# A change to a kernel

A Trainium2 kernel in Tile for eight cores. Each change is traced through the code before it is run; then its result is given, and at the end why.

## The inputs

From the reference program:

~~~python
kernel_name = 'mk_vit_tower_d1_tok_img256_4c2545'
~~~

The reference program's inputs, by name, type and shape, before any split over the cores:

~~~text
x: bfloat16 [16, 3, 512, 512]
L0_tok_W: bfloat16 [256, 768]
L0_tok_b: bfloat16 [256]
L0_attn_w_qkv: bfloat16 [256, 768]
L0_attn_w_out: bfloat16 [256, 256]
L0_attn_b_out: bfloat16 [256]
L0_attn_kan_a: bfloat16 [256]
L0_attn_kan_b: bfloat16 [256]
L0_ffn_sW1: bfloat16 [256, 256]
L0_ffn_sb1: bfloat16 [256]
L0_ffn_sW2: bfloat16 [256, 128]
L0_ffn_sb2: bfloat16 [128]
L0_ffn_sW3: bfloat16 [128, 256]
L0_ffn_sb3: bfloat16 [256]
L0_ffn_eW1: bfloat16 [4, 256, 128]
L0_ffn_eb1: bfloat16 [4, 128]
L0_ffn_eW2: bfloat16 [4, 128, 64]
L0_ffn_eb2: bfloat16 [4, 64]
L0_ffn_eW3: bfloat16 [4, 64, 256]
L0_ffn_eb3: bfloat16 [4, 256]
L0_ffn_gW: bfloat16 [256, 4]
L0_ffn_gb: bfloat16 [4]
~~~

## The kernel

This version passes the check below. Parts that the changes do not touch are left out, as marked.

~~~python
import itertools
from collections import deque
import numpy as np
# ... lines 4 to 13 stand in the diff
PSUM = bass.MemoryType.PSUM
NTOK = 1024
CW = 512
CSC = 65536.0 / (4.0 * np.pi)
WSC = 16.0
MR = 1.5 * 2.0**23 * 2048.0
SINSC = float(2.0 * np.pi / 65536.0 * (1.0 - 1e-6))
PSC = 32.0 ** -0.5
# ... lines 22 to 24 left out
def _consts():
    ru = np.zeros((128, 4, 2, 128), np.float32)
    rv = np.zeros((128, 4, 64), np.float32)
    for j in range(4):
# ... lines 29 to 39 left out
        for c in range(64):
            rv[64, j, c] = -1538.0 if (c % 8) < 4 else -1536.0
    rr = np.zeros((128, 2, 32), np.float32)
# ... lines 43 to 45 left out
    mask = np.zeros((128, 4, 8), np.float32)
    for p in range(128):
        mask[p, p // 32, :] = 1.0
    rep = np.zeros((16, 2, 128), np.float32)
    for i in range(16):
        for t in range(2):
            for g in range(4):
                rep[i, t, g * 32 + t * 16 + i] = 1.0
    ident = np.zeros((128, 2, 256), np.float32)
    for p in range(128):
        ident[p, 0, p] = 1.0
        ident[p, 1, 128 + p] = 1.0
# ... lines 58 to 64 stand in the diff
        if p >= 64:
            mag[0, 2, p] = 3074.0
    isl = np.zeros((128, 1), np.float32)
    for p in range(128):
        isl[p] = 1.0 if 32 <= p < 64 else 0.0
    tri = np.tile((np.arange(4)[None, :] < np.arange(4)[:, None]).astype(np.float32).reshape(1, 16), (128, 4))
# ... lines 71 to 77 stand in the diff
class K:
    def __init__(self, tc, ins, out, dev):
        self.tc, self.nc, self.ins, self.out, self.dev = tc, tc.nc, ins, out, dev
        self.lag = deque()
    def pa(self):
# ... lines 83 to 88 stand in the diff
                self.lag.popleft()()
    def setup(self):
        nc, ins, C = self.nc, self.ins, self.const
        cs = _consts()
        shapes = dict(ident=BF16, mag=F16, ru=F16, rv=F16, rr=BF16, mask=F32, rep=BF16, sel=BF16)
        self.t = t = {n: C.tile(list(cs[n].shape), d, name="c_" + n) for n, d in shapes.items()}
        def table(n, eng):
            eng.dma_start(out=t[n][:], in_=nc.inline_tensor(cs[n], name="tab_" + n)[:, :])
        with self.tc.sbuf_pool(name="wtmp", bufs=1) as W:
            wn = W.tile([128, 2, 768], BF16, name="wn")
            wq = W.tile([128, 2, 768], BF16, name="wq")
# ... lines 100 to 106 stand in the diff
            table("mag", nc.scalar)
            table("ru", nc.scalar)
            table("rv", nc.scalar)
            ab = W.tile([16, 2, 8, 2], BF16, name="ab")
            for n, k in enumerate(("L0_attn_kan_a", "L0_attn_kan_b")):
                nc.sync.dma_start(out=ab[:, n, :, :].rearrange("p q r -> p (q r)"),
# ... lines 113 to 119 stand in the diff
            self.ones256 = C.tile([128, 128], BF16, name="ones256")
            nc.vector.memset(self.ones256[:], 1.0 / 256.0)
            self.ones32 = C.tile([128, 32], BF16, name="ones32")
# ... lines 123 to 129 stand in the diff
            self.lncs = C.tile([128, 1], F32, name="lncs")
            nc.vector.memset(self.lncs[:], float(np.log(CSC / WSC)))
            self.wq = C.tile([128, 2, 256], F16, name="wq")
            self.wkd = C.tile([128, 2, 4, 2, 2, 32], F16, name="wkd")
            self.wk = C.tile([128, 2, 256], F16, name="wk")
            self.wv = C.tile([128, 2, 256], F16, name="wv")
            self.wks = C.tile([128, 2, 2, 4, 3, 4, 8], F16, name="wks")
            nc.vector.memset(self.wks[:], 0.0)
            warm = W.tile([128, 512], BF16, name="warm")
            nc.vector.memset(warm[:], 0.0)
# ... lines 140 to 146 stand in the diff
            idn = self.id3[:, 0, 0:128]
            for q in range(4):
                ps = self.pd()
                pb = ps[:].bitcast(BF16).rearrange("p (x t f) -> p x t f", x=4, t=2)
                for x in range(4):
# ... lines 152 to 159 stand in the diff
                        self.wkd[:, et, :, :, m, :].rearrange("p h j d -> p (h j) d"),
                        wq[:, et, 256:512].rearrange("p (h d) -> p h d", d=32), WSC)
                for tt in range(2):
                    for x in range(2):
                        nc.vector.tensor_scalar_mul(
                            self.wks[:, et, tt, :, x, :, :].rearrange("p s j r -> p j s r"),
                            wq[:, et, 256 + 128 * tt:256 + 128 * tt + 128].rearrange("p (j s r) -> p j s r", j=4, s=4), WSC)
                for tt in range(2):
                    nc.vector.tensor_scalar_mul(
                        self.wk[:, et, 128 * tt:128 * tt + 128].rearrange("p (s j r) -> p j s r", s=4, j=4),
                        wq[:, et, 256 + 128 * tt:256 + 128 * tt + 128].rearrange("p (j s r) -> p j s r", j=4, s=4), -WSC)
            for et in range(2):
                nc.vector.tensor_scalar_mul(self.wv[:, et, :], wq[:, et, 512:768], WSC)
                nc.vector.tensor_scalar_mul(self.wq[:, et, :], wq[:, et, 0:256], WSC)
            self.kan_weights(ab, W)
    def setup2(self):
        nc, ins, C = self.nc, self.ins, self.const
        todo = []
        def vec(name, pat, shape):
            b = C.tile(shape, BF16, name="b_" + name)
# ... lines 180 to 188 left out
        self.wo = wload("wo", ins["L0_attn_w_out"][:, :].rearrange("(t p) k -> p t k", p=128), [128, 2, 256])
# ... lines 190 to 195 left out
        self.sw1 = wload("sw1", ins["L0_ffn_sW1"][:, :].rearrange("(t p) k -> p t k", p=128), [128, 2, 256])
        self.sw2 = wload("sw2", ins["L0_ffn_sW2"][:, :].rearrange("(t p) k -> p t k", p=128), [128, 2, 128])
        self.sw3 = wload("sw3", ins["L0_ffn_sW3"][:, :], [128, 256])
        self.ew1 = C.tile([128, 4, 2, 128], BF16, name="ew1")
        self.ew2 = C.tile([128, 4, 64], BF16, name="ew2")
        self.ew3 = C.tile([128, 2, 256], BF16, name="ew3")
# ... lines 202 to 205 left out
        self.gw = wload("gw", ins["L0_ffn_gW"][:, :].rearrange("(t p) k -> p t k", p=128), [128, 2, 4])
        self.gb = wload("gb", ins["L0_ffn_gb"][:].rearrange("(o k) -> o k", o=1), [1, 4])
        self.b3 = C.tile([5, 256], BF16, name="b3")
# ... lines 209 to 212 left out
    def kan_weights(self, ab, W):
        nc, ins, C = self.nc, self.ins, self.const
        if True:
# ... lines 216 to 230 left out
            ps = self.pd()
            for tA in range(2):
                nc.tensor.matmul(ps[:, 0:16], lhsT=self.t["rep"][:, 128 * tA:128 * tA + 128],
                                 rhs=gc[:, tA, :, :, :].rearrange("p c b q -> p (c b q)"),
                                 start=(tA == 0), stop=(tA == 1))
            self.wT = C.tile([128, 2, 32], BF16, name="wT")
            mk = self.t["mask"][:, 0:32].rearrange("p (g v) -> p g v", g=4)
# ... lines 238 to 272 stand in the diff
        if not have:
            nc.gpsimd.tensor_copy(hb, h)
# ... lines 275 to 281 stand in the diff
            nc.vector.tensor_tensor(hc[:, et, 0:n], h[:, et, :], pm[:, 0:n], ALU.subtract)
            if fast:
                nc.scalar.activation(sq[:, et, 0:n], hc[:, et, 0:n], ACTF.Square)
            else:
                nc.vector.tensor_tensor(sq[:, et, 0:n], hc[:, et, 0:n], hc[:, et, 0:n], ALU.mult)
        for _ in range(3):
# ... lines 288 to 294 stand in the diff
        rs = lv
        if bias is None:
            nc.scalar.activation(rs[:, 0:n], lv[:, 0:n], ACTF.Exp, scale=-0.5)
        else:
            nc.scalar.activation(rs[:, 0:n], lv[:, 0:n], ACTF.Exp, scale=-0.5, bias=bias[:])
        yield
        self.lnout = hc, rs
    def ln1(self, b, c, fast, hb=None):
        nc, wk = self.nc, self.work
        sl = slice(CW * c, CW * c + CW)
        have = hb is not None
        if not have:
            hb = wk.tile([128, 2, CW], BF16, name="hb", bufs=2)
        yield from self.ln(self.h[b][:, :, sl], hb[:], CW, self.lncs, fast, have)
        hc, rs = self.lnout
        xn = wk.tile([128, 2, CW], F16, name="xn", bufs=2)
        for et in range(2):
            nc.vector.tensor_tensor(xn[:, et, :], hc[:, et, :], rs[:], ALU.mult)
        self.xn[b, c] = xn
        yield
    def kproj_direct(self, b, c):
        nc, wk = self.nc, self.work
        sl = slice(CW * c, CW * c + CW)
        xn = self.xn[b, c]
        ck = self.t["mag"][:, 256:352]
        for t in range(2):
# ... lines 321 to 328 stand in the diff
                nc.vector.scalar_tensor_tensor(self.ys[t][0:96, s, sl], y, self.isl[0:96, 0:1], hi[0:96, :], ALU.mult, ALU.subtract)
                yield
    def kproj(self, b, c, fast):
        nc, wk = self.nc, self.work
        sl = slice(CW * c, CW * c + CW)
        xn = self.xn[b, c]
        engs = [nc.sync, nc.gpsimd] if fast else [nc.sync]
        n = 0
# ... lines 337 to 344 stand in the diff
            nc.vector.tensor_scalar(hi[:], y, MR, MR, ALU.add, ALU.subtract)
            nc.vector.tensor_tensor(lo[:], hi[:], y, ALU.subtract)
            ys = self.ys[t]
            for s in range(4):
                for x, q in ((0, hi), (1, lo)):
                    engs[n % len(engs)].dma_start(out=ys[32 * x:32 * x + 32, s, sl], in_=q[32 * s:32 * s + 32, :])
                    n += 1
            yield
    def qv(self, b, c, fast):
        nc = self.nc
        sl = slice(CW * c, CW * c + CW)
        xn = self.xn[b, c]
# ... lines 357 to 363 stand in the diff
                for m in range(2):
                    r = 64 * (j % 2) + 32 * m
                    nc.sync.dma_start(out=self.qz[b][r:r + 32, 4 * t + j, sl], in_=qc[32 * j:32 * j + 32, :])
            yield
        for p2 in range(2):
            ps = self.pd()
# ... lines 370 to 377 stand in the diff
        nc = self.nc
        sl = slice(CW * c, CW * c + CW)
        xn = self.xn[b, c]
        for hp2 in range(2):
            pc = self.pa()
            for i in range(2):
# ... lines 384 to 391 stand in the diff
            yield
    def sin_tile(self, pp, name, bufs):
        o = self.uvp.tile([128, 2, CW], BF16, name=name, bufs=bufs)
        y = pp[:].bitcast(I16).rearrange("p (h n s) -> p h n s", h=2, s=2)[:, :, :, 0]
        self.nc.scalar.activation(o[:], y, ACTF.Sin, scale=SINSC)
        return o
    def kan(self, b):
        nc = self.nc
        ru = self.t["ru"][:].rearrange("p (j k f) -> p j k f", j=4, k=2)
        rv = self.t["rv"][:].rearrange("p (j f) -> p j f", j=4)
        rr = self.t["rr"][:].rearrange("p (s f) -> p s f", s=2)
        def T(P, st, g, jj, m):
            v, u = st["v"], st["u"]
            Tt = self.pd()
            for sp in range(2):
                for k in range(2):
                    q = 64 * sp + 32 * k
                    nc.tensor.matmul(Tt[q:q + 32, :], lhsT=self.wT[:, m, :], rhs=u[sp, k][:, jj, :],
                                     start=True, stop=True, tile_position=(0, q))
            z = self.zp.tile([128, CW], BF16, name="z")
# ... lines 412 to 424 left out
        for c in range(2):
            sl = slice(CW * c, CW * c + CW)
            for hp in range(4):
                t, j0 = hp // 2, 2 * (hp % 2)
                ys = self.ys[t]
                blk = {}
                for g in range(2):
# ... lines 432 to 452 left out
                    self.lag.append(lambda blk=blk, st=st, g=g, hp=hp, sl=sl: R(blk, st, g, hp, sl))
    def attn(self, b):
        nc = self.nc
        def AV(blk, p, kt, t):
            if kt == 0:
                blk["av"] = self.pd()
            av = blk["av"]
            for hl in range(2):
                for jj in range(2):
                    j = 2 * hl + jj
                    h = 4 * t + j
                    nc.tensor.matmul(av[32 * j:32 * j + 32, 0:256], lhsT=self.vt[b][:, kt, 32 * h:32 * h + 32], rhs=p[:, jj, hl, :],
                                     start=(kt == 0), stop=(kt == 7), tile_position=(0, 32 * j), skip_group_check=True)
            for hl in range(2):
                for jj in range(2):
                    j = 2 * hl + jj
                    nc.tensor.matmul(av[32 * j:32 * j + 32, 256:512], lhsT=self.ones32[:], rhs=p[:, jj, hl, :],
                                     start=False, stop=(kt == 7), tile_position=(0, 32 * j), skip_group_check=True)
            if kt == 7:
# ... lines 472 to 482 stand in the diff
                    for hl in range(2):
                        for jj in range(2):
                            for ct in range(4):
                                nc.tensor.matmul(S[32 * ct:32 * ct + 32, 512 * jj + 256 * hl:512 * jj + 256 * hl + 256],
                                                 lhsT=self.kT[b][:, 2 * t + hl, 128 * kt + 32 * ct:128 * kt + 32 * ct + 32],
                                                 rhs=self.qz[b][:, 2 * (2 * t + hl) + jj, qs],
                                                 start=(hl == 0), stop=True, tile_position=(0, 32 * ct), skip_group_check=True)
                    p = self.ptp.tile([128, 2, 2, 256], BF16, name="pt")
                    nc.scalar.activation(p[:].rearrange("p j h q -> p (j h q)"), S[:], ACTF.Exp, scale=PSC)
                    self.pump(2 if len(self.lag) > 1 else 1)
                    self.lag.append(lambda blk=blk, p=p, kt=kt, t=t: AV(blk, p, kt, t))
                    yield
    def ffn(self, b, off, N, fast=False):
        nc, wk = self.nc, self.work
        nt = N // 128
        sl = slice(off, off + N)
        h2 = wk.tile([128, 2, CW], F32, name="h2")
        hb2 = wk.tile([128, 2, CW], BF16, name="hb", bufs=2)
# ... lines 501 to 507 stand in the diff
        hc, rs = self.lnout
        xn = wk.tile([128, 2, CW], BF16, name="xn2")
        for et in range(2):
            nc.vector.tensor_tensor(xn[:, et, 0:N], hc[:, et, 0:N], rs[:, 0:N], ALU.mult)
        yield
        yield
        pg = self.pd()
# ... lines 515 to 521 stand in the diff
        def small(name, shape, d=F32):
            return wk.tile(shape, d, name=name)
        def bc(a):
            return a[:].rearrange("p (n o) -> p n o", o=1).to_broadcast([128, nt, 4])
        mx = small("mx", [128, nt])
        V.tensor_reduce(mx[:], g3, AX.X, ALU.max)
        ex = small("ex", [128, nt, 4])
        V.tensor_tensor(ex[:], g3, bc(mx), ALU.subtract)
        yield
        nc.scalar.activation(ex[:], ex[:], ACTF.Exp)
        sm = small("sm", [128, nt])
        V.tensor_reduce(sm[:], ex[:], AX.X, ALU.add)
        V.reciprocal(sm[:], sm[:])
        pr = small("pr", [128, nt, 4])
        V.tensor_tensor(pr[:], ex[:], bc(sm), ALU.mult)
        cnt = small("cnt", [128, nt, 4])
        gt = small("gt", [128, 4 * nt, 4])
        eq = small("eq", [128, 4 * nt, 4])
        for n in range(nt):
# ... lines 541 to 544 left out
        tri = self.t["mask"][:, 33:97].rearrange("p (n e) -> p n e", e=4)[:, 0:4 * nt, :]
        V.tensor_tensor(eq[:], eq[:], tri, ALU.mult)
        V.tensor_tensor(gt[:], gt[:], eq[:], ALU.add)
        V.tensor_reduce(cnt[:].rearrange("p n e -> p (n e)"), gt[:], AX.X, ALU.add)
        V.tensor_scalar(cnt[:], cnt[:], 1.5, None, ALU.is_lt)
        V.tensor_reduce(mx[:], pr[:], AX.X, ALU.max)
        V.tensor_tensor(pr[:], pr[:], bc(mx), ALU.subtract)
        yield
        yield
        nc.scalar.activation(pr[:], pr[:], ACTF.Exp)
        yield "PRE"
        V.tensor_tensor(pr[:], pr[:], cnt[:], ALU.mult)
        V.tensor_reduce(sm[:], pr[:], AX.X, ALU.add)
        V.reciprocal(sm[:], sm[:])
        wt = small("wtt", [128, nt, 5], BF16)
        nc.gpsimd.memset(wt[:], 1.0)
        V.tensor_tensor(wt[:, :, 0:4], pr[:], bc(sm), ALU.mult)
        yield
        pt = self.pd()
        ptb = pt[:].bitcast(BF16)
# ... lines 565 to 584 stand in the diff
            else:
                V.tensor_scalar(e1[:, 0:N], pe1[:, 0:N], self.eb1[:, e:e + 1], 0.0, ALU.add, ALU.max)
            e1s.append(e1)
            yield
# ... lines 589 to 595 stand in the diff
        for r in range(2):
# ... lines 597 to 603 stand in the diff
            nc.tensor.matmul(pw[:, 0:N], lhsT=self.t["sel"][:, 128 * r:128 * r + 128], rhs=wT[:, 0:N], start=True, stop=True)
            V.tensor_tensor(g2[:, r, 0:N], pw[:, 0:N], e2[:, 0:N], ALU.mult)
            yield
        yield
# ... lines 608 to 622 stand in the diff
                nc.scalar.copy(dst, ps[:].rearrange("p (i f) -> p i f", i=2))
            else:
                V.tensor_copy(dst, ps[:].rearrange("p (i f) -> p i f", i=2))
            yield
    def exp_table(self):
        self.nc.scalar.preload_act_table_set("natural_log_exp_and_others")
    def drive(self, main, fillers, rate):
        acc, n = 0.0, 0
        pending = list(fillers)
        for _ in main:
            n += 1
            acc += rate
            while acc >= 1.0:
                acc -= 1.0
                for f in pending:
                    if f[0] <= n:
                        try:
                            next(f[1])
                        except StopIteration:
                            pending.remove(f)
                        break
# ... lines 644 to 649 stand in the diff
            if x == mark:
                return
    def flush(self):
        while self.lag:
            self.pump()
    def run(self):
# ... lines 656 to 658 left out
        with (P("const", 1) as self.const, P("pers", 1) as pers, P("big", 2) as self.big,
              Q("psa", 2) as self.psa, Q("psd", 4) as self.psd):
            self.xt, self.xn = {}, {}
            t8 = lambda n: pers.tile([128, 4, NTOK], BF16, name=n)
            self.h = [pers.tile([128, 2, NTOK], F32, name=f"h{b}") for b in range(2)]
            self.vt = [pers.tile([128, 8, 256], BF16, name=f"vt{b}") for b in range(2)]
# ... lines 665 to 670 stand in the diff
                  tc.manual_schedule(engines={mybir.EngineType.PE, mybir.EngineType.Activation})):
                run = lambda *gs: [None for g in gs for _ in g]
                ch = itertools.chain
                self.exp_table()
# ... lines 675 to 722 stand in the diff
    body(tc, ins, outs[0])
~~~

## The check

Each version is built for the chip and then run in the instruction-level simulator with its race detector on. The run must end, and the outputs must be finite and agree with the reference within bounds. A version can fail by a data race, a semaphore race, a deadlock, NaN or inf, wrong values, a read of memory that it has not written, or a refusal by the build. The simulator fills memory that was never written with NaN and refuses most reads of bytes that still belong to an earlier tile. Tile gives a tile its slot at its first write; tiles of one tag take their slots in the order in which the code first writes them, while other ready work may be reordered; a deadlock over slots is found when the kernel is built.

## Change 1, to the kernel above

~~~diff
--- before.py
+++ after.py
@@ -4,10 +4,12 @@
 import ml_dtypes
 import concourse.tile as tile
 from concourse import bass, mybir
+from concourse.kernels.custom_comms.mesh import tile_mesh_allgather_device
 F32 = mybir.dt.float32
 BF16 = mybir.dt.bfloat16
 F16 = mybir.dt.float16
 I16 = mybir.dt.int16
+I32 = mybir.dt.int32
 ACTF = mybir.ActivationFunctionType
 ALU = mybir.AluOpType
 AX = mybir.AxisListType
@@ -58,7 +60,8 @@
     sel = np.zeros((5, 2, 128), np.float32)
     for e in range(4):
         sel[e, e // 2, (e % 2) * 64:(e % 2) * 64 + 64] = 1.0
-    mag = np.full((1, 3, 128), 3072.0, np.float32)
+    mag = np.zeros((128, 3, 128), np.float32)
+    mag[0] = 3072.0
     for p in range(128):
         if (p // 32) % 2 == 0:
             mag[0, 1, p] = 3076.0
@@ -71,7 +74,7 @@
     mask = np.concatenate([mask.reshape(128, 32), isl, tri], axis=1)
     h = np.float16
     bf = ml_dtypes.bfloat16
-    return dict(ident=ident.reshape(128, 512).astype(bf), mag=mag.reshape(1, 384).astype(h),
+    return dict(ident=ident.reshape(128, 512).astype(bf), mag=mag.reshape(128, 384).astype(h),
                 ru=ru.reshape(128, 1024).astype(h), rv=rv.reshape(128, 256).astype(h), rr=rr.reshape(128, 64).astype(bf),
                 mask=mask.astype(np.float32), rep=rep.reshape(16, 256).astype(bf),
                 sel=sel.reshape(5, 256).astype(bf))
@@ -83,6 +86,11 @@
         return self.psa.tile([128, 1024], F32, name="pa")
     def pd(self):
         return self.psd.tile([128, 512], F32, name="pd")
+    def mm(self, out, lhsT, rhs, start, stop):
+        for ct in range(lhsT.shape[-1] // 32):
+            c = slice(32 * ct, 32 * ct + 32)
+            self.nc.tensor.matmul(out[c], lhsT=lhsT[:, c], rhs=rhs, start=start, stop=stop,
+                                  tile_position=(0, 32 * ct), skip_group_check=True)
     def pump(self, n=1):
         for _ in range(n):
             if self.lag:
@@ -100,7 +108,7 @@
             tokb = W.tile([128, 2], BF16, name="tokb")
             table("ident", nc.sync)
             nc.scalar.dma_start(out=wn[:], in_=ins["L0_tok_W"][:, :].rearrange("(t p) k -> p t k", p=128))
-            self.load_x(0)
+            self.load_x(0, 0, [nc.sync, nc.scalar])
             with nc.allow_non_contiguous_dma("small bias vectors"):
                 nc.scalar.dma_start(out=tokb[:], in_=ins["L0_tok_b"][:].rearrange("(t p) -> p t", p=128))
             nc.sync.dma_start(out=wq[:], in_=ins["L0_attn_w_qkv"][:, :].rearrange("(t p) k -> p t k", p=128))
@@ -113,7 +121,7 @@
                                   in_=ins[k][:].rearrange("(i w) -> i w", i=16))
             for n in ("rep", "mask", "rr"):
                 table(n, nc.sync)
-            self.load_x(1)
+            self.load_x(0, 1, [nc.sync])
             for q in range(2):
                 nc.gpsimd.memset(self.ys[q][64:96, :, CW:], -8192.0)
             self.id3 = t["ident"][:].rearrange("p (t f) -> p t f", t=2)
@@ -123,7 +131,7 @@
             nc.vector.memset(self.ones32[:], 1.0)
             self.onesr = C.tile([1, 128], BF16, name="onesr")
             nc.vector.memset(self.onesr[:], 1.0)
-            self.row4096 = C.tile([1, 512], F16, name="row4096")
+            self.row4096 = C.tile([128, 512], F16, name="row4096")
             nc.vector.memset(self.row4096[:], 4096.0)
             self.epst = C.tile([128, 1], F32, name="epst")
             nc.vector.memset(self.epst[:], EPS)
@@ -140,7 +148,7 @@
             ps = self.pd()
             for _ in range(9):
                 nc.tensor.matmul(ps[:], lhsT=self.ones256[:], rhs=warm[:], start=True, stop=True)
-            self.wt = C.tile([128, 16, 2, 128], BF16, name="wt")
+            self.wt = C.tile([128, 8, 2, 128], BF16, name="wt")
             nc.vector.memset(self.wt[:, :, :, :].rearrange("p x t f -> p (x t f)")[32:64, :], 0.0)
             self.tokb = C.tile([128, 2], F32, name="f_tokb")
             nc.vector.tensor_copy(self.tokb[:], tokb[:])
@@ -152,8 +160,9 @@
                     for et in range(2):
                         src = wn[:, et, :].rearrange("p (r x) -> p x r", x=16)[:, 4 * q + x, :]
                         nc.tensor.transpose(pb[0:48, x, et, :], src, idn)
-                nc.vector.tensor_copy(self.wt[0:48, 4 * q:4 * q + 4, :, :], pb[0:48, :, :, :])
-                nc.scalar.copy(self.wt[64:112, 4 * q:4 * q + 4, :, :], pb[0:48, :, :, :])
+                p4 = pb.rearrange("p (i o) t f -> p i o t f", o=2)
+                nc.vector.tensor_copy(self.wt[0:48, 2 * q:2 * q + 2, :, :], p4[0:48, :, 0, :, :])
+                nc.scalar.copy(self.wt[64:112, 2 * q:2 * q + 2, :, :], p4[0:48, :, 1, :, :])
             for et in range(2):
                 for m in range(2):
                     nc.vector.tensor_scalar_mul(
@@ -238,35 +247,31 @@
             for m in range(2):
                 src = ps[:, 8 * m:8 * m + 8].rearrange("p (o v) -> p o v", o=1).to_broadcast([128, 4, 8])
                 nc.vector.tensor_tensor(self.wT[:, m, :].rearrange("p (g v) -> p g v", g=4), mk, src, ALU.mult)
-    def load_x(self, b):
-        nc = self.nc
+    def load_x(self, b, c, engs):
         xt = self.big.tile([128, 16, 512], BF16, name="big")
         x = self.ins["x"]
-        for half in range(2):
-            for c in range(3):
-                src = x[b, c, 256 * half:256 * half + 256, :].rearrange("(n y) w -> y n w", y=16)
-                eng = nc.scalar if (half == 1 and b == 0) else nc.sync
-                eng.dma_start(out=xt[64 * half + 16 * c:64 * half + 16 * c + 16, :, :], in_=src)
-        self.xt[b] = xt
-    def embed(self, b, hb=None):
+        n = 0
+        for ch in range(3):
+            src = x[b, ch, 256 * c:256 * c + 256, :].rearrange("(n y) w -> y n w", y=16)
+            for r, w in ((16 * ch, 0), (64 + 16 * ch, 1)):
+                engs[n % len(engs)].dma_start(out=xt[r:r + 16, :, 0:512 - w], in_=src[:, :, w:])
+                n += 1
+            if ch == 0:
+                engs[-1].dma_start(out=xt[48:64, :, :], in_=src)
+        self.xt[b, c] = xt
+    def embed(self, b, c, hb=None):
         nc = self.nc
-        xt = self.xt[b]
+        xt = self.xt[b, c]
+        sl = slice(CW * c, CW * c + CW)
         for et in range(2):
-            ps = [self.pd(), self.pd()]
-            for px in range(16):
-                for half in range(2):
-                    r = slice(64 * half, 64 * half + 48)
-                    nc.tensor.matmul(ps[half][:].rearrange("p (n w) -> p n w", n=16),
-                                     lhsT=self.wt[r, px, et, :],
-                                     rhs=xt[r, :, :].rearrange("p n (w x) -> p n w x", x=16)[:, :, :, px],
-                                     start=(px == 0), stop=(px == 15))
-                if px % 4 == 3:
-                    yield
-            for half in range(2):
-                sl = slice(CW * half, CW * half + CW)
-                nc.vector.tensor_scalar_add(self.h[b][:, et, sl], ps[half][:], self.tokb[:, et:et + 1])
-                if hb is not None:
-                    nc.scalar.activation(hb[half][:, et, :], ps[half][:], ACTF.Identity, bias=self.tokb[:, et:et + 1])
+            ps = self.pd()
+            for i in range(8):
+                self.mm(ps[:].rearrange("p (n w) -> p n w", n=16), self.wt[0:112, i, et, :],
+                        xt[0:112, :, :].rearrange("p n (w x) -> p n w x", x=16)[:, :, :, 2 * i], i == 0, i == 7)
+                yield
+            if hb is not None:
+                nc.scalar.activation(hb[:, et, :], ps[:], ACTF.Identity, bias=self.tokb[:, et:et + 1])
+            nc.vector.tensor_scalar_add(self.h[b][:, et, sl], ps[:], self.tokb[:, et:et + 1])
         yield
     def ln(self, h, hb, n, bias, fast, have=False):
         nc, wk = self.nc, self.work
@@ -275,7 +280,7 @@
             yield
         pm = self.pd()
         for et in range(2):
-            nc.tensor.matmul(pm[:, 0:n], lhsT=self.ones256[:], rhs=hb[:, et, :], start=(et == 0), stop=(et == 1))
+            self.mm(pm[:, 0:n], self.ones256[:], hb[:, et, :], et == 0, et == 1)
         hc = wk.tile([128, 2, CW], F32, name="hc")
         sq = wk.tile([128, 2, CW], BF16, name="sq")
         for et in range(2):
@@ -288,7 +293,7 @@
             yield
         pv = self.pd()
         for et in range(2):
-            nc.tensor.matmul(pv[:, 0:n], lhsT=self.ones256[:], rhs=sq[:, et, 0:n], start=(et == 0), stop=(et == 1))
+            self.mm(pv[:, 0:n], self.ones256[:], sq[:, et, 0:n], et == 0, et == 1)
         yield
         lv = wk.tile([128, CW], F32, name="lv")
         nc.scalar.activation(lv[:, 0:n], pv[:, 0:n], ACTF.Ln, bias=self.epst[:])
@@ -321,8 +326,9 @@
             for s in range(4):
                 ps = self.pd()
                 for et in range(2):
-                    nc.tensor.matmul(ps[0:96, :], lhsT=self.wks[:, et, t, s, :, :, :].rearrange("p x j r -> p (x j r)"), rhs=xn[:, et, :], start=(et == 0), stop=False)
-                nc.tensor.matmul(ps[0:96, :], lhsT=ck, rhs=self.row4096[:], start=False, stop=True)
+                    self.mm(ps[0:96, :], self.wks[:, et, t, s, :, :, :].rearrange("p x j r -> p (x j r)"), xn[:, et, :], et == 0, False)
+                    yield
+                self.mm(ps[0:96, :], ck, self.row4096[:], False, True)
                 y = ps[0:96, :].bitcast(I16).rearrange("p (n s) -> p n s", s=2)[:, :, 0]
                 hi = wk.tile([128, CW], F16, name="hi", bufs=2)
                 nc.vector.tensor_scalar(hi[0:96, :], y, MR, MR, ALU.add, ALU.subtract)
@@ -337,8 +343,9 @@
         for t in range(2):
             ps = self.pd()
             for et in range(2):
-                nc.tensor.matmul(ps[:], lhsT=self.wk[:, et, 128 * t:128 * t + 128], rhs=xn[:, et, :], start=(et == 0), stop=False)
-            nc.tensor.matmul(ps[:], lhsT=self.t["mag"][:, 0:128], rhs=self.row4096[:], start=False, stop=True)
+                self.mm(ps[:], self.wk[:, et, 128 * t:128 * t + 128], xn[:, et, :], et == 0, False)
+                yield
+            self.mm(ps[:], self.t["mag"][:, 0:128], self.row4096[:], False, True)
             y = ps[:].bitcast(I16).rearrange("p (n s) -> p n s", s=2)[:, :, 0]
             hi = wk.tile([128, CW], F16, name="hi", bufs=2)
             lo = wk.tile([128, CW], F16, name="lo", bufs=2)
@@ -357,7 +364,8 @@
         for t in range(2):
             ps = self.pd()
             for et in range(2):
-                nc.tensor.matmul(ps[:], lhsT=self.wq[:, et, 128 * t:128 * t + 128], rhs=xn[:, et, :], start=(et == 0), stop=(et == 1))
+                self.mm(ps[:], self.wq[:, et, 128 * t:128 * t + 128], xn[:, et, :], et == 0, et == 1)
+                yield
             qc = self.work.tile([128, CW], BF16, name="qc", bufs=2)
             nc.vector.tensor_scalar_mul(qc[:], ps[:], 1.0 / CSC)
             for j in range(4):
@@ -370,8 +378,8 @@
             for i in range(2):
                 kt = 2 * p2 + i
                 for et in range(2):
-                    nc.tensor.matmul(ps[:, 256 * i:256 * i + 256], lhsT=xn[:, et, 128 * kt:128 * kt + 128],
-                                     rhs=self.wv[:, et, :], start=(et == 0), stop=(et == 1))
+                    self.mm(ps[:, 256 * i:256 * i + 256], xn[:, et, 128 * kt:128 * kt + 128], self.wv[:, et, :], i == 0 and et == 0, et == 1)
+                yield
             nc.vector.tensor_scalar_mul(self.vt[b][:, 4 * c + 2 * p2:4 * c + 2 * p2 + 2, :], ps[:].rearrange("p (i f) -> p i f", i=2), 1.0 / CSC)
             yield
     def mc(self, b, c):
@@ -384,8 +392,8 @@
                 hp = 2 * hp2 + i
                 o = pc[:, CW * i:CW * i + CW]
                 for et in range(2):
-                    nc.tensor.matmul(o, lhsT=self.wkd[:, et, hp, :, :, :].rearrange("p j m d -> p (j m d)"), rhs=xn[:, et, :], start=(et == 0), stop=False)
-                nc.tensor.matmul(o, lhsT=self.t["mag"][:, 128:256], rhs=self.row4096[:], start=False, stop=True)
+                    self.mm(o, self.wkd[:, et, hp, :, :, :].rearrange("p j m d -> p (j m d)"), xn[:, et, :], et == 0, False)
+                self.mm(o, self.t["mag"][:, 128:256], self.row4096[:], False, True)
             y = pc[:].bitcast(I16).rearrange("p (h n s) -> p h n s", h=2, s=2)[:, :, :, 0]
             nc.scalar.activation(self.kT[b][:, 2 * hp2:2 * hp2 + 2, sl], y, ACTF.Sin, scale=SINSC)
             self.pump()
@@ -472,11 +480,13 @@
                 rc = self.work.tile([128, 256], F32, name="rc")
                 nc.vector.reciprocal(rc[:], av[:, 256:512])
                 nc.vector.tensor_tensor(self.oT[b][:, t, blk["qs"]], av[:, 0:256], rc[:], ALU.mult)
+                nc.vector.tensor_reduce(self.fl[b][:, blk["n"]:blk["n"] + 1], rc[:], AX.X, ALU.max)
+                nc.vector.tensor_reduce(self.fl[b][:, 8 + blk["n"]:9 + blk["n"]], av[:, 256:512], AX.X, ALU.max)
         self.exp_table()
         for qc in range(4):
             qs = slice(256 * qc, 256 * qc + 256)
             for t in range(2):
-                blk = {"qs": qs}
+                blk = {"qs": qs, "n": 2 * qc + t}
                 for kt in range(8):
                     ks = slice(128 * kt, 128 * kt + 128)
                     S = self.pa()
@@ -501,7 +511,8 @@
         for et in range(2):
             ps = self.pd()
             for t in range(2):
-                nc.tensor.matmul(ps[:, 0:N], lhsT=self.wo[:, t, 128 * et:128 * et + 128], rhs=self.oT[b][:, t, sl], start=(t == 0), stop=(t == 1))
+                self.mm(ps[:, 0:N], self.wo[:, t, 128 * et:128 * et + 128], self.oT[b][:, t, sl], t == 0, t == 1)
+                yield
             nc.vector.scalar_tensor_tensor(h2[:, et, 0:N], ps[:, 0:N], self.bout[:, et:et + 1], self.h[b][:, et, sl], ALU.add, ALU.add)
         yield
         yield from self.ln(h2[:, :, 0:N], hb2[:, :, 0:N], N, None, fast)
@@ -515,7 +526,7 @@
         g3 = pg[:, 0:4 * nt].rearrange("p (n e) -> p n e", n=nt)
         for n in range(nt):
             for et in range(2):
-                nc.tensor.matmul(g3[:, n, :], lhsT=xn[:, et, 128 * n:128 * n + 128], rhs=self.gw[:, et, :], start=(et == 0), stop=False)
+                nc.tensor.matmul(g3[:, n, :], lhsT=xn[:, et, n:N:nt], rhs=self.gw[:, et, :], start=(et == 0), stop=False)
             nc.tensor.matmul(g3[:, n, :], lhsT=self.onesr[:], rhs=self.gb[:], start=False, stop=True)
         yield
         V = nc.vector
@@ -565,20 +576,20 @@
         for n in range(nt):
             nc.tensor.transpose(ptb[0:5, 128 * n:128 * n + 128], wt[:, n, :], self.id3[:, 0, 0:128])
         wT = small("wTt", [5, CW], BF16)
-        V.tensor_copy(wT[:, 0:N], ptb[0:5, 0:N])
+        V.tensor_copy(wT[:, 0:N].rearrange("e (p n) -> e n p", n=nt), ptb[0:5, 0:N].rearrange("e (n p) -> e n p", n=nt))
         yield
         s1 = wk.tile([128, 2, CW], BF16, name="s1")
         for q in range(2):
             ps = self.pd()
             for et in range(2):
-                nc.tensor.matmul(ps[:, 0:N], lhsT=self.sw1[:, et, 128 * q:128 * q + 128], rhs=xn[:, et, 0:N], start=(et == 0), stop=(et == 1))
+                self.mm(ps[:, 0:N], self.sw1[:, et, 128 * q:128 * q + 128], xn[:, et, 0:N], et == 0, et == 1)
             V.tensor_scalar(s1[:, q, 0:N], ps[:, 0:N], self.sb1[:, q:q + 1], 0.0, ALU.add, ALU.max)
             yield
         e1s = []
         for e in range(4):
             pe1 = self.pd()
             for et in range(2):
-                nc.tensor.matmul(pe1[:, 0:N], lhsT=self.ew1[:, e, et, :], rhs=xn[:, et, 0:N], start=(et == 0), stop=(et == 1))
+                self.mm(pe1[:, 0:N], self.ew1[:, e, et, :], xn[:, et, 0:N], et == 0, et == 1)
             e1 = wk.tile([128, CW], BF16, name="e1", bufs=4)
             if fast:
                 nc.scalar.activation(e1[:, 0:N], pe1[:, 0:N], ACTF.Relu, bias=self.eb1[:, e:e + 1])
@@ -589,7 +600,7 @@
         s2 = wk.tile([128, CW], BF16, name="s2")
         ps = self.pd()
         for q in range(2):
-            nc.tensor.matmul(ps[:, 0:N], lhsT=self.sw2[:, q, :], rhs=s1[:, q, 0:N], start=(q == 0), stop=(q == 1))
+            self.mm(ps[:, 0:N], self.sw2[:, q, :], s1[:, q, 0:N], q == 0, q == 1)
         V.tensor_scalar(s2[:, 0:N], ps[:, 0:N], self.sb2[:, 0:1], 0.0, ALU.add, ALU.max)
         yield
         g2 = wk.tile([128, 2, CW], BF16, name="g2")
@@ -597,7 +608,9 @@
             pe2 = self.pd()
             for q in range(2):
                 e = 2 * r + q
-                nc.tensor.matmul(pe2[64 * q:64 * q + 64, 0:N], lhsT=self.ew2[:, e, :], rhs=e1s[e][:, 0:N], start=True, stop=True, tile_position=(0, 64 * q))
+                for k in range(2):
+                    nc.tensor.matmul(pe2[64 * q + 32 * k:64 * q + 32 * k + 32, 0:N], lhsT=self.ew2[:, e, 32 * k:32 * k + 32], rhs=e1s[e][:, 0:N],
+                                     start=True, stop=True, tile_position=(0, 64 * q + 32 * k))
             e2 = wk.tile([128, CW], BF16, name="e2")
             V.tensor_scalar(e2[:, 0:N], pe2[:, 0:N], self.eb2[:, r:r + 1], 0.0, ALU.add, ALU.max)
             pw = self.pd()
@@ -608,15 +621,16 @@
         for n2 in range(nt // 2):
             ps = self.pd()
             for i in range(2):
-                n = 2 * n2 + i
-                ts_ = slice(128 * n, 128 * n + 128)
+                ts_ = slice(2 * n2 + i, N, nt)
                 o = ps[:, 256 * i:256 * i + 256]
-                nc.tensor.matmul(o, lhsT=s2[:, ts_], rhs=self.sw3[:], start=True, stop=False)
+                self.mm(o, s2[:, ts_], self.sw3[:], i == 0, False)
                 for r in range(2):
-                    nc.tensor.matmul(o, lhsT=g2[:, r, ts_], rhs=self.ew3[:, r, :], start=False, stop=False)
+                    self.mm(o, g2[:, r, ts_], self.ew3[:, r, :], False, False)
+                yield
                 for et in range(2):
-                    nc.tensor.matmul(o[:, 128 * et:128 * et + 128], lhsT=hb2[:, et, ts_], rhs=self.id3[:, 0, 0:128], start=False, stop=False)
-                nc.tensor.matmul(o, lhsT=wT[:, ts_], rhs=self.b3[:], start=False, stop=True)
+                    self.mm(o[:, 128 * et:128 * et + 128], hb2[:, et, ts_], self.id3[:, 0, 0:128], False, False)
+                nc.tensor.matmul(o, lhsT=wT[:, ts_], rhs=self.b3[:], start=False, stop=True, skip_group_check=True)
+                yield
             r0 = off // 128 + 2 * n2
             dst = self.res[b][:, r0:r0 + 2, :]
             if fast:
@@ -644,6 +658,56 @@
         for f in pending:
             for _ in f[1]:
                 pass
+    def flag(self, b):
+        nc, wk = self.nc, self.work
+        mx = wk.tile([128, 1], F32, name="flm")
+        nc.vector.tensor_reduce(mx[:], self.fl[b][:], AX.X, ALU.max)
+        bad = wk.tile([128, 1], BF16, name="flb")
+        nc.vector.tensor_scalar(bad[:], mx[:], 1e18, None, ALU.is_gt)
+        yield
+        ps = self.pd()
+        nc.tensor.matmul(ps[0:32, 0:1], lhsT=self.ones32[:], rhs=bad[:], start=True, stop=True, tile_position=(0, 0))
+        cnt = wk.tile([1, 1], I32, name="flc")
+        nc.vector.tensor_copy(cnt[:], ps[0:1, 0:1])
+        self.cnt = cnt
+        yield
+    def guard(self, b, chunks):
+        rv = self.nc.values_load(self.cnt[0:1, 0:1], min_val=0, max_val=128)
+        with self.tc.If(rv > 0):
+            self.attn_max(b)
+            for off, N in chunks:
+                for _ in self.ffn(b, off, N):
+                    pass
+    def attn_max(self, b):
+        nc, wk = self.nc, self.work
+        for h in range(8):
+            for qt in range(8):
+                qs = slice(128 * qt, 128 * qt + 128)
+                S = self.pa()
+                for k in range(2):
+                    nc.tensor.matmul(S[:, 512 * k:512 * k + 512], lhsT=self.qz[b][:, h, qs], rhs=self.kT[b][:, h // 2, 512 * k:512 * k + 512], start=True, stop=True)
+                mx = wk.tile([128, 1], F32, name="fmx")
+                nc.vector.tensor_reduce(mx[:], S[:], AX.X, ALU.max)
+                nc.vector.tensor_scalar_mul(mx[:], mx[:], -PSC)
+                p = self.ptp.tile([128, 2, 2, 256], BF16, name="pt")
+                pf = p[:].rearrange("p j h q -> p (j h q)")
+                sm = wk.tile([128, 1], F32, name="fsm")
+                nc.scalar.activation(pf, S[:], ACTF.Exp, scale=PSC, bias=mx[:], accum_out=sm[:])
+                nc.vector.reciprocal(sm[:], sm[:])
+                nc.vector.tensor_scalar_mul(pf, pf, sm[:, 0:1])
+                tp = self.pd()
+                tb = tp[:].bitcast(BF16)
+                for kt in range(8):
+                    nc.tensor.transpose(tb[:, 128 * kt:128 * kt + 128], pf[:, 128 * kt:128 * kt + 128], self.id3[:, 0, 0:128])
+                pT = self.ptp.tile([128, 2, 2, 256], BF16, name="pt")
+                pTf = pT[:].rearrange("p j h q -> p (j h q)")
+                nc.vector.tensor_copy(pTf, tb)
+                o = self.pd()
+                r = slice(32 * (h % 4), 32 * (h % 4) + 32)
+                for kt in range(8):
+                    nc.tensor.matmul(o[r, 0:128], lhsT=self.vt[b][:, kt, 32 * h:32 * h + 32], rhs=pTf[:, 128 * kt:128 * kt + 128],
+                                     start=(kt == 0), stop=(kt == 7), tile_position=(0, r.start))
+                nc.vector.tensor_copy(self.oT[b][r, h // 4, qs], o[r, 0:128])
     def until(self, gen, mark):
         for x in gen:
             yield
@@ -665,6 +729,7 @@
             self.ys = [pers.tile([128, 4, NTOK], F16, name=f"ys{t}") for t in range(2)]
             self.setup()
             self.isl = self.t["mask"][:, 32:33]
+            self.fl = [pers.tile([128, 16], F32, name=f"fl{b}") for b in range(2)]
             self.kT = [t8("kT0"), t8("kT1")]
             self.qz = [pers.tile([128, 8, NTOK], BF16, name="qz0"), None]
             with (P("work", 1) as self.work, P("uvp", 1) as self.uvp, P("zp", 5) as self.zp, P("ptp", 3) as self.ptp,
@@ -675,48 +740,60 @@
                 self.setup2()
                 nc.gpsimd.memset(self.qz[0][:], 0.0)
                 hb0 = [self.work.tile([128, 2, CW], BF16, name="hb", bufs=2) for _ in range(2)]
-                run(self.embed(0, hb0))
+                run(self.embed(0, 0, hb0[0]))
+                self.load_x(1, 0, [nc.sync])
+                a = self.ln1(0, 0, True, hb0[0])
+                for _ in range(4):
+                    next(a)
+                run(self.embed(0, 1, hb0[1]))
+                self.load_x(1, 1, [nc.sync])
+                run(a)
+                kp = self.kproj_direct(0, 0)
+                for _ in range(6):
+                    next(kp)
+                run(self.ln1(0, 1, True, hb0[1]))
+                self.drive(ch(self.mc(0, 0), self.kan(0)),
+                           [(1, kp), (1, self.kproj(0, 1, True)), (6, self.mc(0, 1)), (6, self.embed(1, 0)), (6, self.embed(1, 1)), (6, self.qv(0, 0, False)), (6, self.qv(0, 1, False))], 1.1)
                 qk = self.big.tile([128, 16, 512], BF16, name="big")
                 self.qz[1] = qk[:].rearrange("p (h i) n -> p h (i n)", i=2)
                 nc.gpsimd.memset(self.qz[1], 0.0)
-                run(self.ln1(0, 0, True, hb0[0]))
-                kp = self.kproj_direct(0, 0)
-                next(kp)
-                next(kp)
-                run(self.ln1(0, 1, True, hb0[1]))
-                self.drive(ch(self.mc(0, 0), self.kan(0)),
-                           [(1, kp), (1, self.kproj(0, 1, True)), (6, self.mc(0, 1)), (6, self.qv(0, 0, False)), (6, self.qv(0, 1, False)), (6, self.embed(1))], 0.8)
                 orr = self.big.tile([128, 16, 512], BF16, name="big")
                 orr = orr[:].rearrange("p (i h) (n) -> p i (h n)", i=4)
                 self.oT = [orr[:, i, :].rearrange("p (t n) -> p t n", t=2) for i in range(2)]
                 self.res = [orr[:, 2 + i, :].rearrange("p (n f) -> p n f", n=8) for i in range(2)]
                 f00 = self.ffn(0, 0, 512)
                 self.drive(self.attn(0),
-                           [(1, ch(self.ln1(1, 0, False), self.kproj(1, 0, False), self.qv(1, 0, False),
-                                   self.ln1(1, 1, False), self.kproj(1, 1, False), self.qv(1, 1, False))),
-                            (36, self.until(f00, "PRE"))], 0.8)
-                self.drive(ch(self.mc(1, 0), self.mc(1, 1), self.kan(1)), [(4, f00)], 0.5)
-                self.drive(self.attn(1), [(3, self.ffn(0, 512, 512)), (35, self.ffn(1, 0, 512)), (51, self.ffn(1, 512, 256))], 1.0)
+                           [(1, ch(self.ln1(1, 0, False), self.kproj(1, 0, False), self.ln1(1, 1, False), self.kproj(1, 1, False),
+                                   self.qv(1, 0, False), self.qv(1, 1, False))),
+                            (36, self.until(f00, "PRE"))], 1.1)
+                self.drive(ch(self.mc(1, 0), self.mc(1, 1), self.kan(1)), [(4, f00), (50, self.flag(0))], 0.5)
+                f01 = ch(self.ffn(0, 512, 512), self.act(lambda: self.guard(0, [(0, 512), (512, 512)])),
+                         self.act(lambda: self.send(0, 0, 512)), self.act(lambda: self.send(0, 512, 512)))
+                self.drive(self.attn(1), [(3, f01), (35, self.ffn(1, 0, 512)), (51, self.ffn(1, 512, 256))], 1.4)
                 self.flush()
+                run(self.flag(1))
+                self.guard(1, [(0, 512), (512, 256)])
+                self.send(1, 0, 512)
+                self.send(1, 512, 256)
                 run(self.ffn(1, 768, 256, True))
-            if self.dev:
-                for b in range(2):
-                    nc.sync.dma_start(out=self.out[b, :, :].rearrange("(n p) e -> p n e", p=128), in_=self.res[b])
-            else:
-                self.gather(pers)
-    def gather(self, pers):
+                self.send(1, 768, 256)
+    def act(self, f):
+        f()
+        yield
+    def send(self, b, off, N):
         tc, nc = self.tc, self.nc
+        nt = N // 128
+        src = self.res[b][:, off // 128:off // 128 + nt, :].rearrange("p n e -> p (n e)")
+        if self.dev:
+            nc.sync.dma_start(out=self.out[b, off:off + N, :].rearrange("(p n) e -> p (n e)", n=nt), in_=src)
+            return
         grp = [list(range(8))]
-        for b in range(2):
-            every = nc.dram_tensor(f"every{b}", [8, 128, 8 * 256], BF16)
-            mine = nc.dram_tensor(f"mine{b}", [128, 8 * 256], BF16)
-            nc.sync.dma_start(out=mine[:, :], in_=self.res[b].rearrange("p n e -> p (n e)"))
-            from concourse.kernels.custom_comms.mesh import tile_mesh_allgather_device
-            tile_mesh_allgather_device(tc, every[:, :, :], mine[:, :], replica_groups=grp)
-            for r in range(8):
-                eng = nc.sync if r % 2 == 0 else nc.scalar
-                eng.dma_start(out=self.out[2 * r + b, :, :].rearrange("(n p) e -> p n e", p=128),
-                              in_=every[r, :, :].rearrange("p (n e) -> p n e", n=8))
+        every = nc.dram_tensor(f"every{b}_{off}", [8, 128, nt * 256], BF16)
+        mine = nc.dram_tensor(f"mine{b}_{off}", [128, nt * 256], BF16)
+        nc.sync.dma_start(out=mine[:, :], in_=src)
+        tile_mesh_allgather_device(tc, every[:, :, :], mine[:, :], replica_groups=grp)
+        dst = self.out[:, :, :].rearrange("(r b) t e -> b r t e", b=2)[b, :, off:off + N, :]
+        nc.sync.dma_start(out=dst.rearrange("r (p n) e -> r p (n e)", n=nt), in_=every[:, :, :])
 def body(tc, ins, out, dev=False):
     K(tc, ins, out, dev).run()
 def kernel(tc, ins, outs):
~~~

### Trace

1. Hunks in order.
- Imports: the allgather at module level, `I32`.
- `mag` becomes 128 rows, zero except row 0; `row4096` 128 rows.
- New `mm`: one matmul per 32 columns of `lhsT`, that is 32 output partitions, `tile_position=(0, 32 * ct)`.
- `load_x(b, c, engs)`: one `big` tile per half image; `wt` shrinks from 16 to 8 entries; `embed(b, c)` contracts 112 rows.
- `ln`, `kproj_direct`, `kproj`, `qv`, `mc`, `ffn`: `mm`, and in `kproj_direct`, `kproj`, `qv` and `ffn` new yields, so `psd` tiles stay open across yields.
- `attn`: writes `fl`. `ffn`: token order strided by `nt`.
- New `flag`, `guard`, `attn_max`, `act`, `send`; the run order and the rates change; `gather` goes.

2. `mag`. Does K=128 change the sum? Rows 1 to 127 of `mag` are 0.0, `row4096` is memset on all 128 rows, so the product is still row 0 of `mag` times 4096 (3072·4096 = 1.5·2^23 where it holds 3072), added last. `table` copies the full 128 by 384. Values unchanged.

3. `load_x`. With ch=0: rows 0-15 get columns 0..511, rows 64-79 get `src[:, :, 1:]` into columns 0..510, rows 48-63 get `src` again. ch=2 fills rows 32-47 and 96-111. Rows 0..111 are all written. Is column 511 of rows 64-111, never written, read? `2 * i` with i=7 and w=31 gives 496+14 = 510. It is not. Rows 112-127 lie outside `xt[0:112]`.

4. `wt`. Rows 32-63 are zeroed, then rows 0-47 and 64-111 are copied over. Rows 48-63 stay 0 against finite pixels. `p4[..., 0, ...]` at q, i is pixel 4q+2i, into entry 2q+i; o=1 is pixel 4q+2i+1, matching the one-column shift. The sum covers all 16 pixel columns.

5. `mm` and written bits. The Trainium skill's PSUM page says a first matmul clears bits over the bank in the quadrants it writes. Each ct owns one quadrant, so four starts do not disturb each other. In `qv`, start is `i == 0 and et == 0`; for i=1, columns 256-511 have clear bits, so et=0 overwrites and et=1 adds. In the `ffn` tail, start is only at i=0: `hb2` adds onto columns already written by `s2`; i=1 finds clear bits. The K=5 matmul `lhsT=wT[:, ts_]` adds across all four quadrants, whose bits are set. Sound.

6. Row tiles. Do matmuls of different row positions meet in one bank? `mm` always uses row 0 and contracts 112 or 128 rows; the K=5 matmul starts at row 0 too, so it shares row group 0 with the others. No separate row tile appears.

7. Token order. `xn[:, et, n:N:nt]` puts token p·nt+n on partition p. `wT` is stored through `"e (p n) -> e n p"` from `"e (n p) -> e n p"`, so column p·nt+n holds that token's weights. The tail uses `slice(2 * n2 + i, N, nt)`: N=512, nt=4, start 3 gives 128 columns. `res` row off//128+2·n2+i holds n. `send` writes `"(p n) e -> p (n e)"`; out row 2r+b follows from `"(r b) t e -> b r t e"`. All consistent; for N=256, nt=2 the same.

8. `big`, two slots. First writes: x(0,0), x(0,1), x(1,0), x(1,1), qk, orr. x(1,0) is loaded after `embed(0, 0)` has been issued, x(1,1) after `embed(0, 1)`. Both `embed(1, *)` are drained by the first drive, and only afterwards comes the qk memset; orr is first written by `attn(0)`. No cycle. Also `qv(1, *)` comes after that memset in the code.

9. `psd`, four slots with PE in code order. `drive` advances only the first eligible filler until it ends, so at most one filler holds a tile open. The old `embed` held two across yields beside `kan`; the new ones hold one. In `attn`, `av` plus one filler tile is two. `a` suspended after four `next` may hold `pv`, whose reader is a later ACT instruction; `embed(0, 1)` takes two more. That is three at most. No deadlock found.

10. Does splitting yields let `kan` read `ys` before `kproj_direct` writes it? Each s now costs three yields. `for _ in range(6): next(kp)` completes s=0 and s=1, as two `next` did. In the drive at 1.1, s=2 completes after 3 filler steps, s=3 after 6 (n=6), t=1 after 18 (n=17), `kproj(0, 1)` after 24 (n=22). `mc(0, 0)` takes n=1,2. The reading and yielding lines of `kan` are left out. Threshold `(50, self.flag(0))` after four `mc` yields suggests at least three yields per g; with four, g=1 begins after n=6, exactly when s=3 is done, and hp=2 after n=18. This is tight, and stays open as a risk of reading unwritten bytes.

11. `xn` has two slots. In the second drive `xn(1, 0)` and `xn(1, 1)` are both held until `mc(1, *)`; all users of `xn(0, *)` finish in the first drive. Good.

12. `fl`. `blk["n"]` runs 0..7, so columns 0..15 are all written. `flag(0)` comes at n≥50, after `mc` and `kan` have pumped the last AV; `flag(1)` follows `flush()`. Every count `values_load` reads is a whole 0..128 in int32.

13. `guard(0)` inside the attn(1) drive. Does the conditional body capture lagged work? Neither `attn_max` nor the printed `ffn` calls `pump`, so no AV lands inside the If. `pt` has three slots: one p is lagged, plus `p` and `pT`, three. `psd`: `av`, `tp`, `o`, three. `kT[0]`, `qz[0]`, `vt[0]`, `h[0]` have no later writer. `ffn(1, 0, 512)` has not begun, as f01 is first in the list, so the single-slot work tags are free. `self.lnout` is set and read inside one ffn.

14. `send`. Five gathers instead of two, each with its own `every` and `mine` names, outside the If, so every core issues all of them. `send(0, ...)` follows `guard(0)` in one chain, `send(1, ...)` follows `guard(1)`. The helper's semaphores are not printed; the Trainium skill does not say how they are reused. The old code called it twice in succession.

15. Operands. `tensor_reduce` reads one PSUM input into fp32 SBUF; `cnt` is a VectorE PSUM read; GpSimd touches no PSUM in the additions. SBUF: `wt` drops 4096 bytes per partition; the additions are tiny.

16. Weighing. No certain fault appears. Open risks are the yield count of `kan` against step 10 (unwritten read), and the If with gathers amid manual scheduling. The riskiest new access is `xt[0:112]` with its shifted rows, closed by the 48-63 load and by the maximum column 510. A pass is forecast.

Verdict before the run: it passes the check (chance of passing: 66 in 100).

### Result

The version deadlocked.

~~~text
concourse.bass_interp.DeadlockException: Deadlock detected!
Tile pt_7592 (needed by I-7585, BassTileConditionalBlock from kernel.py::676) is waiting for a slot of tag 'pt' (without tag= or offset=, a tile's tag is its name) of pool 'ptp' (bufs=3); only 1 of that tag's slots is held (by pt_7560), but this control-flow block can't start until as many are free as its body uses.
If the tiles on a line above must be live at the same time, raise bufs= for their tag or give some of them another tag.
Core 0, ins I-10219, InstMatmult from kernel.py::496 deadlocked waiting for instruction I-7585, BassTileConditionalBlock from kernel.py::676 to start in instruction I-10219
Core 0, ins I-10219, InstMatmult from kernel.py::496 deadlocked waiting for instruction I-9603, InstMatmult from kernel.py::688 to start in instruction I-10219
Core 0, ins I-10220, InstMatmult from kernel.py::496 deadlocked waiting for instruction I-9603, InstMatmult from kernel.py::688 to start in instruction I-10220
Core 0, ins I-10220, InstMatmult from kernel.py::496 deadlocked waiting for instruction I-10219, InstMatmult from kernel.py::496 to start in instruction I-10220
Core 0, ins I-10221, InstMatmult from kernel.py::496 deadlocked waiting for instruction I-10219, InstMatmult from kernel.py::496 to start in instruction I-10221
Core 0, ins I-10222, InstMatmult from kernel.py::496 deadlocked waiting for instruction I-102
~~~

## Trying a fix

The conditional at line 676 needs `pt_7592`, while `pt_7560` holds one of three `pt` slots. Since `guard(1)` follows `flush()`, this is `guard(0)` inside `attn(1)`. `attn` writes `p` and appends its `AV` reader to `self.lag`; the filler then opens the If. That reader is issued behind it on the manually ordered PE, yet the block waits for every slot its body uses. The printed waits at lines 496 and 688 follow; the message is cut. Step 13 wrongly counted the body as two slots. The line at fault runs `guard(0)` at an arbitrary yield. Flushing there alone would free `pt`, but `av` stays open until kt=7, and the body likely fills all four `psd` slots. The repair must wait for kt=7, then flush, which keeps the early sends.

~~~diff
--- before.py
+++ after.py
@@ -502,4 +502,5 @@
                     self.pump(2 if len(self.lag) > 1 else 1)
                     self.lag.append(lambda blk=blk, p=p, kt=kt, t=t: AV(blk, p, kt, t))
+                    self.edge = kt == 7
                     yield
     def ffn(self, b, off, N, fast=False):
@@ -671,4 +672,10 @@
         nc.vector.tensor_copy(cnt[:], ps[0:1, 0:1])
         self.cnt = cnt
+        yield
+    def guard_at_edge(self, b, chunks):
+        while not self.edge:
+            yield
+        self.flush()
+        self.guard(b, chunks)
         yield
     def guard(self, b, chunks):
@@ -768,5 +775,5 @@
                             (36, self.until(f00, "PRE"))], 1.1)
                 self.drive(ch(self.mc(1, 0), self.mc(1, 1), self.kan(1)), [(4, f00), (50, self.flag(0))], 0.5)
-                f01 = ch(self.ffn(0, 512, 512), self.act(lambda: self.guard(0, [(0, 512), (512, 512)])),
+                f01 = ch(self.ffn(0, 512, 512), self.guard_at_edge(0, [(0, 512), (512, 512)]),
                          self.act(lambda: self.send(0, 0, 512)), self.act(lambda: self.send(0, 512, 512)))
                 self.drive(self.attn(1), [(3, f01), (35, self.ffn(1, 0, 512)), (51, self.ffn(1, 512, 256))], 1.4)
~~~

At kt=7 the flush issues the last `AV`, its reciprocal and its multiply ahead of the If, so no `pt` or `av` slot waits on work behind it. The first filler is exhausted up to the guard, so its tiles are read too. After `attn(1)` ends `edge` is true, so the drain cannot spin. The main risks are faults hidden so far: the yield count of `kan`, the gathers under manual scheduling, and the body's own slots. Chance of passing: 72 in 100.

The patched version passed the check.

The run confirms that waiting for kt=7 and then flushing lets both conditionals start; the patched version was not run on a chip. The patch cures the fault. It gives up filler work during the wait, up to seven yields of `attn(1)`, and the lag at the flush. Whether the flush would do without the kt=7 wait is not proven, so the `psd` reason stays likely. `guard(1)` needs no mending.

## Why change 1 failed

The rule comes from the message: where a conditional block's body uses no tile of a tag that was written before the block, the block starts only when as many slots of that tag are free as its body uses. So where the body uses every slot of a tag, as it does here for `pt`, a tile of that tag that is written before the block and that the body does not use must have its reader issued before it as well. Before the change there was no conditional: each `pt` tile waited for one slot only, and `pump` had issued an earlier `AV` by then, so the deferred readers did no harm.

On a chip. The build stops while the instructions are being ordered, so no program exists and nothing reaches a chip.

The trace in hindsight. Step 13 went wrong. It looked at the right place and closed it with "one p is lagged, plus `p` and `pT`, three". That adds live tiles as if the block were straight-line code. It assumed, unchecked, that two free slots let the conditional start while the lagged tile keeps the third. Its own remark that no AV lands inside the If was the warning: the AV then lands after it. The append before each `yield`, `P("ptp", 3)` and the PE entry in `manual_schedule` showed this.

The `psd` sum in that step makes the same error: it counts one `tp` and one `o` as live, though `attn_max` writes such a pair in every pass, and it omits the tiles of the `ffn` in the body, all with `av` open. Whether that alone would block is not run.

In step 10, the exhausted `kp` costs one further filler step, so `kproj(0, 1)` ends after 25 steps, at n=23, not 22. The order that step leaves open and the gathers of steps 14 and 16 stand in the patched version too, and it passed.

To carry over. When a conditional block is issued inside a software pipeline with deferred readers, list every tile written before it that its body does not use and whose reader is issued after it. For each such tag, compare the remaining slots with all the slots the body uses, not with its momentary live count.
